# A change to a kernel

A Trainium2 kernel in raw Bass. Each change is traced through the code before it is run; then its result is given, and at the end why.

## The inputs

From the reference program:

~~~python
kernel_name = 'mk_gnn_resnorm_d2_gnn_r8_3a8b81'
~~~

The reference program's inputs, by name, type and shape:

~~~text
x: float32 [1250, 512]
src: int32 [21250]
dst: int32 [21250]
edge_attr_20: float32 [21250, 20]
edge_attr_3: float32 [21250, 3]
edge_weight: float32 [21250]
L0_gnn_Ws_self: float32 [3, 512, 512]
L0_gnn_Ws_neigh: float32 [3, 512, 512]
L0_gnn_bs: float32 [3, 512]
L1_gnn_W_in2f_s: float32 [128, 128]
L1_gnn_W_in2f_v: float32 [128, 128]
L1_gnn_Wf1: float32 [20, 128]
L1_gnn_bf1: float32 [128]
L1_gnn_Wf2: float32 [128, 768]
L1_gnn_bf2: float32 [768]
L1_gnn_W1_s: float32 [256, 128]
L1_gnn_W1_v: float32 [256, 128]
L1_gnn_W2_s: float32 [128, 128]
L1_gnn_W2_v: float32 [128, 128]
~~~

## The kernel

This version passes the check below. Parts that the changes do not touch are left out, as marked.

~~~python
from contextlib import ExitStack
import concourse.bass as bass
from concourse import mybir
F32 = mybir.dt.float32
F32R = mybir.dt.float32r
BF16 = mybir.dt.bfloat16
I32 = mybir.dt.int32
I16 = mybir.dt.int16
ALU = mybir.AluOpType
ACT = mybir.ActivationFunctionType
AX = mybir.AxisListType
P = 128
LN_EPS = 1e-5
PI = 3.141592653589793
Y0 = (1.0 / (4.0 * PI)) ** 0.5
Y1 = (3.0 / (4.0 * PI)) ** 0.5
REC = 32
C_ONE, C_CUT, C_DIR, C_DST, C_OWN = 20, 21, 22, 25, 26
NF = C_ONE + 1
M_SCALED, M_SA, M_SB, M_VA, M_ALL = 0, 1, 2, 3, 6
N_SUMS = 8
def plan(n_nodes, n_edges):
    nb = -(-n_nodes // P)
    gt = 4
    gsz = gt * P
    groups = (n_edges + nb * (gsz - 1)) // gsz
    groups += 1 - groups % 2
    ep = max(k for k in range(1, P + 1) if n_edges % k == 0)
    return nb, gt, gsz, groups, ep, n_edges // ep
def over_groups(engine, groups, body):
    body(0, 0)
    body(1, 1)
    with engine.Fori(0, (groups - 5) // 2, 1) as i:
        body(2 * i + 2, 0)
        body(2 * i + 3, 1)
    body(groups - 3, 0)
    body(groups - 2, 1)
    body(groups - 1, 0)
def gnn_resnorm(nc, x, src, dst, edge_f, edge_r, edge_w, ws_self, ws_neigh, bs,
                w_in_s, w_in_v, wf1, bf1, w_f2, bf2, w1_s, w1_v, w2_s, w2_v, out):
    N, D = x.shape
    E = src.shape[0]
    LAYERS = ws_self.shape[0]
    C = w_in_s.shape[0]
    K = D // P
    NB, GT, GSZ, G, EP, ET = plan(N, E)
    T = G * GT
    NP = NB * P
    TAIL = N - (NB - 1) * P
    SH = GSZ.bit_length() - 1
    SLICES = [(s, min(s + 512, NP)) for s in range(0, NP, 512)]
    ST = 5
    assert C == P and D == 4 * P and ET % (2 * ST) == 0 and GSZ == 1 << SH and LAYERS == 3
    slots = nc.dram_tensor("edge_slots", (P * T, REC), F32, kind="Internal").ap()
    table = nc.dram_tensor("node_rows", (NP, D), F32, kind="Internal").ap()
    with ExitStack() as ctx:
        def sb(name, shape, dt=F32):
            return ctx.enter_context(nc.sbuf_tensor(name, shape, dt))
        def sem(name):
            return ctx.enter_context(nc.semaphore(name))
        def at(offset, name, shape, dt=F32):
            return nc.alloc_sbuf_tensor_at(name, shape, dt, offset=offset)
        ps = ctx.enter_context(nc.psum_tensor("ps", [P, 8, 512], F32))
        psf = ps[:, :, :].rearrange("p b n -> p (b n)")
        bias = sb("bias", [P, D])
        WIN = sb("WIN", [P, 2, P])
# ... lines 67 to 99 left out
        R_AT = -(-nc.sbuf_base // 64) * 64
        R_HT = R_AT + 4 * NB * NP
        R_G = R_HT + 8 * K * NP
        R_WS = R_G + 8 * NB * D
        R_WN = R_WS + 8 * K * D
        R_RAW = R_WN + 8 * K * D
        assert R_RAW + 4 * K * D + 4 * ET <= nc.sbuf_usable_end, (R_RAW + 4 * K * D + 4 * ET, nc.sbuf_usable_end)
        AT = at(R_AT, "AT", [P, NB * NP])
        AT_r = at(R_AT, "AT_r", [P, NB, NP], F32R)
        AT_rounded = AT_r[:, :, :].rearrange("p j n -> p (j n)")
        HT = at(R_HT, "HT", [P, 2, K, NP], F32R)
        S0 = at(R_HT + 4 * K * NP, "S0", [P, K, NP])
        GN = at(R_G, "GN", [P, 2, NB, D], F32R)
        Ws = at(R_WS, "Ws", [P, 2, K, D], F32R)
        Wn = at(R_WN, "Wn", [P, 2, K, D], F32R)
        raw = at(R_RAW, "raw", [P, K, D])
# ... lines 116 to 126 left out
        row_i = at(R_RAW + 4 * K * D, "row_i", [EP, ET], I32)[:, :]
        r_raw = ht[:, 0:3 * ET]
        r_sq = ht[:, 3 * ET:6 * ET]
        dst_i = ht[:, 6 * ET:7 * ET].bitcast(I32)
        src_i = ht[:, 7 * ET:8 * ET].bitcast(I32)
        w_raw = ht[:, 8 * ET:9 * ET]
        blk_i = ht[:, 9 * ET:10 * ET].bitcast(I32)
        blk_f = ht[:, 10 * ET:11 * ET]
        place_f = ht[:, 11 * ET:12 * ET]
        place_i = ht[:, 12 * ET:13 * ET].bitcast(I32)
        place_lo = ht[:, 13 * ET:14 * ET].bitcast(I32)
        place_hi = ht[:, 14 * ET:15 * ET].bitcast(I32)
        norm = ht[:, 15 * ET:18 * ET]
        SHARE = T // 4
        shares = (x_in[:, :, :].rearrange("p u n -> p (u n)")[:, 0:SHARE * REC],
                  tmp[:, :, :, :].rearrange("p a b n -> p (a b n)")[:, 0:SHARE * REC])
        oh_dst = at(R_WN, "oh_dst", [P, 4, NP], BF16)
        oh_own = at(R_WN + 8 * NP, "oh_own", [P, 4, P], BF16)
        DH = 5
        deg_hots = at(R_WN, "deg_hots", [EP, DH, NP], BF16)
        degrees = tmp[0:1, :, :, :].rearrange("p a b d -> p (a b d)")[:, 0:NP]
        NC = 1024
        counts_sb = x_in[:, :, :].rearrange("p u n -> p (u n)")
        X = at(R_WN, "X", [P, NB, D])
        XT = at(R_HT + 4 * K * NP, "XT", [P, K, NP])
        TAB = at(R_AT + 4 * K * NP, "TAB", [P, K, NP])
        NA = N_SUMS * P
        agg = at(R_AT, "agg", [P, NB * NA])
        o = R_AT + 4 * NB * NA
        WF = at(o, "WF", [P, 2, 4, P], F32R)
        W1 = at(o + 4096, "W1", [P, 2, 2, P])
# ... lines 158 to 185 left out
        hot = at(o, "hot", [P, 4, P], F32R)
        o += 16 * P
        dots = x_in[:, :, 0:3 * P].rearrange("p u (i f) -> p u i f", i=3)
        msg = at(R_G + 4 * T * REC, "msg", [P, 4, M_ALL, P])
        assert 4 * T * REC + 16 * M_ALL * P <= 8 * NB * D
        assert o <= R_G
        half_agg = NB * NA // 2
        assert half_agg == K * NP
        agg_t = at(R_HT, "agg_t", [P, 2, 8, P])
        sv = at(R_HT + 8192, "sv", [P, 2, 4, P])
        s_tmp = at(R_HT + 12288, "s_tmp", [P, 2, 3, P])
        s = {name: sem(name) for name in (
            "edges_loaded", "x_loaded_0", "x_loaded_1", "x_loaded_2", "x_loaded_3", "weights_loaded",
            "edge_weights_loaded", "raw_loaded", "bias_loaded", "w_hi", "w_split", "pads_written",
            "consts_made", "zeroed", "sort_step", "counts_ready", "blocks_known", "totals_ready", "edge_copied", "norm_sq",
            "norm_ready", "staged", "scattered_0", "scattered_1", "rec_loaded_0", "rec_loaded_1", "rec_split",
            "one_hots", "tile_summed", "block_added", "counts_copied", "counts_added", "deg_hots", "deg_summed", "deg_copied", "deg_ready", "inv_ready",
            "max_ready", "max_turned", "many_ready", "h_turned", "ht_hi", "ht_done", "g_ready", "g_hi",
            "g_done", "own_ready", "own_copied", "dense_ready", "mean_ready", "dense_step", "h_ready", "z_ready", "x_turned", "xt_copied", "var_ready", "std_ready", "x1_ready", "table_ready", "table_copied",
            "table_written", "prep", "staged_f", "f_turned", "ft_copied", "hid_ready",
            "hid_abs", "hid_exp", "hid_ln", "hid_done", "w_ready", "msg_ready", "dot_step", "dot_begun", "act_turns", "hid_full", "hid_hi", "vb_hi", "vb_lo", "rec_hi",
            "va_ready", "edges_summed", "agg_added", "agg_zeroed", "filter_prep", "idx_copied",
            "turns", "agg_turned", "agg_copied", "s_ready", "s_step", "v_copied", "sv_ready", "o_ready",
            "z_step", "out_ready", "written")}
        gathered = [[sem(f"gathered_{h}_{k}") for k in range(GT)] for h in range(2)]
        block = ctx.enter_context(nc.Block())
        def atleast(eng, semaphore, value):
            if not isinstance(value, int) or value > 0:
                eng.wait_ge(semaphore, value)
        class Chain:
            def __init__(self, eng, semaphore):
                self.eng, self.semaphore, self.n = eng, semaphore, 0
            def __call__(self, instruction):
                instruction.then_inc(self.semaphore, 1)
                self.n += 1
                self.eng.wait_ge(self.semaphore, self.n)
        PREPARED = 11
        SORTED = 24
        HALVES = ET // ST
        @block.sync
        def _(sp):
            sp.dma_start(dst_i, dst.rearrange("(p t) -> p t", p=EP)).then_inc(s["edges_loaded"], 16)
# ... lines 228 to 230 left out
            sp.dma_start(f_raw, edge_f.rearrange("(p t) c -> p (t c)", p=EP)).then_inc(s["edges_loaded"], 16)
            sp.dma_start(raw[:, :, :], ws_neigh[0, :, :].rearrange("(k p) n -> p k n", p=P)).then_inc(s["raw_loaded"], 16)
            def load_x(b, load):
                n = P if b < NB - 1 else TAIL
                sp.dma_start(x_in[0:n, load % 4, :], x[b * P:b * P + n, :]).then_inc(s[f"x_loaded_{load % 4}"], 16)
# ... lines 236 to 240 left out
            for i in range(4):
                sp.dma_start(slot_rows[:, i * n:(i + 1) * n], pads[:, :]).then_inc(s["pads_written"], 16)
            sp.wait_ge(s["zeroed"], 3)
            for buf, w in ((WIN[:, 0, :], w_in_s), (WIN[:, 1, :], w_in_v), *((wf1_raw[q:q + NF - 1, :], wf1) for q in range(0, P, 32)),
                           *((wf1_raw[q + NF - 1:q + NF, :], bf1.rearrange("(a f) -> a f", a=1))
                             for q in range(0, P, 32))):
                sp.dma_start(buf, w).then_inc(s["weights_loaded"], 16)
            sp.dma_start(bias[:, :], bs[0:1, :].to_broadcast([P, D])).then_inc(s["bias_loaded"], 16)
            sp.wait_ge(s["w_split"], 1)
            sp.dma_start(raw[:, :, :], ws_self[0, :, :].rearrange("(k p) n -> p k n", p=P)).then_inc(s["raw_loaded"], 16)
            for b in range(4, NB):
                sp.wait_ge(s["h_turned"], b - 3)
                load_x(b, b)
            sp.wait_ge(s["scattered_0"], 16 * ST * (HALVES // 2))
            sp.wait_ge(s["scattered_1"], 16 * ST * (HALVES // 2))
            sp.wait_ge(s["h_turned"], NB)
            sp.wait_ge(s["deg_ready"], 1)
            for i in range(4):
                if i >= 2:
                    sp.wait_ge(s["rec_split"], 2 * (i - 1))
                sp.dma_start(shares[i % 2], slot_rows[:, i * SHARE * REC:(i + 1) * SHARE * REC]).then_inc(s[f"rec_loaded_{i % 2}"], 16)
            with sp.Fori(0, LAYERS - 1, 1) as i:
                for u, w in ((0, ws_neigh), (1, ws_self)):
                    sp.wait_ge(s["w_split"], 2 * i + 2 + u)
                    sp.dma_start(raw[:, :, :], w[bass.ds(i + 1, 1), :, :].rearrange("a (k p) n -> p (a k) n", p=P)
                                 ).then_inc(s["raw_loaded"], 16)
                sp.wait_ge(s["dense_step"], 2 * NB * i + 2 * NB)
                sp.dma_start(bias[:, :], bs[bass.ds(i + 1, 1), :].to_broadcast([P, D])).then_inc(s["bias_loaded"], 16)
            for b in range(4):
                load_x(b, NB + b)
            for b in range(4, NB):
                sp.wait_ge(s["z_ready"], b - 3)
                load_x(b, NB + b)
            sp.wait_ge(s["dense_ready"], LAYERS * NB)
            for buf, w in ((rec[:, :], slot_rows), (wf2_raw[:, :], w_f2),
                           (W1[:, 0, :, :], w1_s.rearrange("(f u) c -> f u c", u=2)),
# ... lines 277 to 292 left out
        def _(pool):
# ... lines 294 to 303 left out
                               pattern=[[1, P]], channel_multiplier=-1).then_inc(s["consts_made"], 1)
            pool.affine_select(out=sel3[:, :], in_=sel3[:, :], compare_op=ALU.not_equal, fill=1.0, base=0,
                               pattern=[[-1, 3]], channel_multiplier=1).then_inc(s["consts_made"], 1)
            pool.iota(iota_g[:, :, :], pattern=[[1, G], [0, NB]], base=0, channel_multiplier=0,
                      allow_small_or_imprecise_dtypes=True).then_inc(s["consts_made"], 1)
            pool.iota(iota_n[:, :], pattern=[[1, NP]], base=0, channel_multiplier=0).then_inc(s["consts_made"], 1)
            pool.wait_ge(s["pads_written"], 64)
            with pool.Fori(0, HALVES // 2, 1) as i:
                for h in range(2):
                    pool.wait_ge(s["staged"], 4 * i + 2 * h + 2)
                    pool.sem_inc(s["turns"], 1)
                    for k in range(ST):
                        pool.indirect_dma_start(
                            out=slots[:, :], out_offset=bass.IndirectOffsetOnAxis(ap=stage_idx[:, h, k:k + 1], axis=0),
                            in_=stage[:, h, k, :], in_offset=None).then_inc(s[f"scattered_{h}"], 16)
            pool.wait_ge(s["blocks_known"], 1)
            pool.wait_ge(s["many_ready"], 1)
            pool.wait_ge(s["prep"], 1)
            def add_counts(g, h, counts):
                pool.wait_ge(s["counts_copied"], g + 1)
                atleast(pool, s["counts_added"], g)
                pool.sem_inc(s["turns"], 1)
                b = nc.gpsimd.value_load(group_block[0:1, bass.ds(g, 1)], min_val=0, max_val=NB - 1)
                a = counts[:, bass.ds(b * NP, NC)]
                pool.tensor_tensor(a, a.bitcast(F32), counts_sb[:, h * NC:(h + 1) * NC], ALU.add).then_inc(s["counts_added"], 1)
            too_many = nc.gpsimd.value_load(many[0:1, 0:1], min_val=0, max_val=1)
            with pool.If(too_many):
                over_groups(pool, G, lambda g, h: add_counts(g, h, AT))
            with pool.Else():
                over_groups(pool, G, lambda g, h: add_counts(g, h, AT_rounded))
            pool.wait_ge(s["rec_split"], 9)
            def copy_index(g, h):
                atleast(pool, s["msg_ready"], 16 * (g - 1))
                pool.tensor_copy(gather_idx[:, h, :], dst_idx[:, bass.ds(g * GT, GT)]).then_inc(s["idx_copied"], 1)
                pool.wait_ge(s["idx_copied"], g + 1)
                pool.sem_inc(s["turns"], 1)
            def gather(h, k):
                pool.indirect_dma_start(
                    out=rows[:, h, k, :], out_offset=None, in_=table[:, :],
                    in_offset=bass.IndirectOffsetOnAxis(ap=gather_idx[:, h, k:k + 1], axis=0),
                ).then_inc(gathered[h][k], 16)
            def edge_group(g, h):
                left = G - 1 - g if isinstance(g, int) else G
                if left >= 1:
                    copy_index(g + 1, 1 - h)
# ... lines 349 to 361 left out
            def split_features(g):
                pool.tensor_tensor(rec_f[:, :, 2:4, 0:NF],
                                   rec[:, bass.ds(g * GT * REC, GT * REC)].rearrange("p (k u c) -> p k u c", u=1, c=REC)
                                   [:, :, :, 0:NF].to_broadcast([P, GT, 2, NF]),
                                   rec_hi[:, :, :].rearrange("p k (u c) -> p k u c", u=1).bitcast(F32)
                                   .to_broadcast([P, GT, 2, NF]), ALU.subtract).then_inc(s["staged_f"], 1)
            def split_hidden(g, h):
                pool.wait_ge(s["hid_hi"], g + 1)
                pool.tensor_tensor(hid[:, h, 1, :], h_full, hid[:, h, 0, :].bitcast(F32), ALU.subtract
                                   ).then_inc(s["hid_done"], 1)
            pool.wait_ge(s["dense_ready"], LAYERS * NB)
            pool.memset(agg[:, 0:half_agg], 0.0).then_inc(s["agg_zeroed"], 1)
            pool.wait_ge(s["rec_hi"], 1)
            split_features(0)
# ... lines 376 to 385 left out
        def _(act):
# ... lines 387 to 392 left out
            act.wait_ge(s["norm_sq"], 1)
            act.activation(norm[:, 0:ET], norm[:, ET:2 * ET], ACT.Sqrt).then_inc(s["norm_ready"], 1)
            act.preload_act_table_set("natural_log_exp_and_others")
            def w_hi(w, n):
                act.wait_ge(s["raw_loaded"], 16 * (n + 1))
                act.activation(w[:, 0, :, :], raw[:, :, :], ACT.Copy).then_inc(s["w_hi"], 1)
            def ht_hi(b, done):
                act.wait_ge(s["h_turned"], done + 1)
                act.activation(HT[:, 0, :, b * P:(b + 1) * P], ps[:, b % 2, :].rearrange("p (k n) -> p k n", k=K),
                               ACT.Copy).then_inc(s["ht_hi"], 1)
            def g_hi(b, done):
                act.wait_ge(s["g_ready"], done + 1)
                act.activation(GN[:, 0, b, :], ps[:, 2 + b % 2, :], ACT.Copy).then_inc(s["g_hi"], 1)
            w_hi(Wn, 0)
            act.wait_ge(s["sort_step"], SORTED)
            def copy_own(b):
                act.wait_ge(s["own_ready"], b + 1)
                act.activation(S0[:, :, b * P:(b + 1) * P], ps[:, 2 + b % 2, :].rearrange("p (k n) -> p k n", k=K),
                               ACT.Copy).then_inc(s["own_copied"], 1)
# ... lines 412 to 418 left out
            act.wait_ge(s["deg_summed"], ET)
            act.activation(degrees, psf[0:1, 2048:2048 + NP], ACT.Copy).then_inc(s["deg_copied"], 1)
            def copy_counts(g, h):
                act.wait_ge(s["tile_summed"], GT * (g + 1))
                atleast(act, s["counts_added"], g - 1)
                act.activation(counts_sb[:, h * NC:(h + 1) * NC], psf[:, 1536 * h:1536 * h + NC], ACT.Copy
                               ).then_inc(s["counts_copied"], 1)
            act.wait_ge(s["rec_split"], 9)
            over_groups(act, G, copy_counts)
            act.wait_ge(s["tile_summed"], T)
# ... lines 429 to 442 left out
            def stage_features(g):
                atleast(act, s["f_turned"], g)
                atleast(act, s["staged_f"], g)
                act.activation(rec_hi[:, :, :],
                               rec[:, bass.ds(g * GT * REC, GT * REC)].rearrange("p (k c) -> p k c", c=REC)[:, :, 0:NF],
                               ACT.Copy).then_inc(s["rec_hi"], 1)
                act.wait_ge(s["rec_hi"], 2 * g + 1)
                act.activation(rec_f[:, :, 0:2, 0:NF], rec_hi[:, :, :].rearrange("p k (u c) -> p k u c", u=1)
                               .bitcast(F32).to_broadcast([P, GT, 2, NF]), ACT.Copy).then_inc(s["rec_hi"], 1)
            for b in range(NB + 1):
# ... lines 453 to 456 left out
                if b == NB:
                    act.wait_ge(s["edge_weights_loaded"], 16 * 7)
                    act.wait_ge(s["filter_prep"], 7)
                    stage_features(0)
                if b >= 1:
# ... lines 462 to 465 left out
            def copy_features(g):
                act.wait_ge(s["f_turned"], g + 1)
                atleast(act, s["hid_ready"], g)
                act.activation(f_t, ps[:, 0, :], ACT.Copy).then_inc(s["ft_copied"], 1)
            def hid_1(g):
                act.wait_ge(s["hid_ready"], g + 1)
                act.activation(h_abs, ps[:, 1, :].rearrange("p (u f) -> p u f", f=P), ACT.Abs).then_inc(s["hid_abs"], 1)
                act.wait_ge(s["hid_abs"], g + 1)
                act.activation(h_exp.rearrange("p (u f) -> p u f", f=P), h_abs, ACT.Exp, scale=-1.0).then_inc(s["hid_exp"], 1)
            def hid_2(g):
                act.wait_ge(s["hid_exp"], g + 1)
                act.activation(h_ln, h_exp, ACT.Ln, bias=half[:, :], scale=0.5).then_inc(s["hid_ln"], 1)
            def hid_hi(g, h):
                act.wait_ge(s["hid_full"], g + 1)
                atleast(act, s["w_ready"], GT * (g - 1))
                act.activation(hid[:, h, 0, :], h_full, ACT.Copy).then_inc(s["hid_hi"], 1)
            def gathered_all(g, h):
                return 16 * (g // 2 + 1) if isinstance(g, int) else 8 * g + (16 if h == 0 else 8)
            def begin_dot(g, h, k):
                n = g * GT + k
                act.wait_ge(gathered[h][k], gathered_all(g, h))
                act.sem_inc(s["act_turns"], 1)
                act.activation(dots[:, k, 0, :], rows[:, h, k, P:2 * P], ACT.Copy,
                               scale=rec[:, bass.ds(n * REC + C_DIR, 1)]).then_inc(s["dot_begun"], 1)
            def direct(g, h, k):
                n = g * GT + k
                act.wait_ge(s["msg_ready"], 4 * n + 2)
                act.activation(vb_hi[:, k, :, :], vb[:, k, :, :], ACT.Copy).then_inc(s["vb_hi"], 1)
                for i in range(3):
                    act.activation(msg[:, k, M_VA + i, :], msg[:, k, M_SCALED, :], ACT.Copy,
                                   scale=rec[:, bass.ds(n * REC + C_DIR + i, 1)]).then_inc(s["va_ready"], 1)
            def group(g, h):
                left = G - 1 - g if isinstance(g, int) else G
# ... lines 499 to 528 left out
            def copy_agg(b):
                act.wait_ge(s["agg_turned"], b + 1)
                if b >= 2:
                    act.wait_ge(s["s_ready"], b - 1)
                for u in range(2):
                    act.activation(agg_t[:, b % 2, 4 * u:4 * u + 4, :],
                                   ps[:, u, :].rearrange("p (m n) -> p m n", m=4), ACT.Copy).then_inc(s["agg_copied"], 1)
# ... lines 536 to 554 left out
        def _(dve):
            v = nc.vector
            v.memset(pads[:, :], 0.0).then_inc(s["zeroed"], 1)
            dve.wait_ge(s["zeroed"], 1)
            v.memset(pads[:, :].rearrange("p (t c) -> p t c", c=REC)[:, :, C_OWN], -1.0).then_inc(s["zeroed"], 1)
            v.memset(wf1_raw[:, :], 0.0).then_inc(s["zeroed"], 1)
            v.memset(ones[:, :], 1.0).then_inc(s["zeroed"], 1)
# ... lines 562 to 566 left out
            v.memset(er[:, :, C_ONE], 1.0).then_inc(s["zeroed"], 1)
            v.memset(er[:, :, C_OWN + 1:REC], 0.0).then_inc(s["zeroed"], 1)
            step = Chain(dve, s["sort_step"])
            step(v.memset(all_ones, 1.0))
# ... lines 571 to 582 left out
            counts = small[0:EP, 0, :]
            v.tensor_tensor(counts, bucket_end[:, 1:NB + 1], bucket_end[:, 0:NB], ALU.subtract).then_inc(s["counts_ready"], 1)
            r3 = lambda a: a.rearrange("p (t c) -> p t c", c=3)
            step(v.tensor_tensor(r_sq, r_raw, r_raw, ALU.mult))
# ... lines 587 to 607 left out
            step(v.scalar_tensor_tensor(out=row_i, in0=place_lo, scalar=float(T), in1=place_hi,
                                        op0=ALU.mult, op1=ALU.add))
            dve.wait_ge(s["norm_ready"], 1)
            step(v.reciprocal(norm[:, 2 * ET:3 * ET], norm[:, 0:ET]))
            step(v.tensor_tensor(er[:, :, C_DIR:C_DIR + 3], r3(r_raw),
# ... lines 613 to 616 left out
            def w_lo(w, n):
                dve.wait_ge(s["w_hi"], n + 1)
                v.tensor_tensor(w[:, 1, :, :], raw[:, :, :], w[:, 0, :, :].bitcast(F32), ALU.subtract).then_inc(s["w_split"], 1)
            def ht_lo(b, u, done):
                dve.wait_ge(s["ht_hi"], done + 1)
                v.tensor_tensor(HT[:, 1, :, bass.ds(b * P, P)], ps[:, u, :].rearrange("p (k n) -> p k n", k=K),
                                HT[:, 0, :, bass.ds(b * P, P)].bitcast(F32), ALU.subtract).then_inc(s["ht_done"], 1)
            def g_lo(b, u, done):
                dve.wait_ge(s["g_hi"], done + 1)
                v.tensor_tensor(GN[:, 1, bass.ds(b, 1), :], ps[:, 2 + u:3 + u, :],
                                GN[:, 0, bass.ds(b, 1), :].bitcast(F32), ALU.subtract).then_inc(s["g_done"], 1)
            def stage_edges(i, h):
                atleast(dve, s[f"scattered_{h}"], 16 * ST * i)
                v.tensor_copy(stage[:, h, :, :].rearrange("p k c -> p (k c)"),
                              E_rec[:, bass.ds((i * 2 + h) * (ST * REC), ST * REC)]).then_inc(s["staged"], 1)
                v.tensor_copy(stage_idx[:, h, :], row_i[:, bass.ds((i * 2 + h) * ST, ST)]).then_inc(s["staged"], 1)
            stage_edges(0, 0)
            stage_edges(0, 1)
# ... lines 635 to 643 left out
            PER = ET // left // DH * DH
            def degree_hots(t, k):
                atleast(dve, s["deg_summed"], t - DH + 1)
                v.tensor_scalar(deg_hots[:, k % DH, :], iota_n[0:EP, :], E_rec[:, bass.ds(t * REC + C_DST, 1)], None,
                                ALU.is_equal).then_inc(s["deg_hots"], 1)
# ... lines 649 to 658 left out
            for k in range(left * PER, ET):
                degree_hots(k, k)
            dve.wait_ge(s["deg_ready"], 1)
            step(v.tensor_scalar(small[:, 8, :], ps[:, 7, 0:NB], 1.0, None, ALU.max))
            v.reciprocal(inv_deg[:, :], small[:, 8, :]).then_inc(s["inv_ready"], 1)
            v.tensor_reduce(small[:, 9, 0:1], small[:, 8, :], axis=AX.X, op=ALU.max).then_inc(s["max_ready"], 1)
            dve.wait_ge(s["max_turned"], 1)
            step(v.tensor_reduce(degree_row[:, :], ps[0:1, 6, 0:P], axis=AX.X, op=ALU.max))
            v.tensor_scalar(many[:, :], degree_row[:, :], 4096.0, None, ALU.is_gt).then_inc(s["many_ready"], 1)
            step(v.tensor_tensor(iota_g[:, :, :], iota_g[:, :, :],
                                 g_end[0:1, :].rearrange("p (a b) -> p a b", a=1).to_broadcast([1, G, NB]), ALU.is_ge))
            step(v.tensor_reduce(blocks_before[:, :], iota_g[:, :, :], axis=AX.X, op=ALU.add))
            v.tensor_scalar(group_block[:, :], blocks_before[:, :], float(NB - 1), None, ALU.min).then_inc(s["blocks_known"], 1)
            dve.wait_ge(s["blocks_known"], 1)
            assert NB <= 16
            step(v.scalar_tensor_tensor(out=pair_block[:, 0:G - 1], in0=group_block[:, 1:G], scalar=16.0,
                                        in1=group_block[:, 0:G - 1], op0=ALU.mult, op1=ALU.add))
            dve.wait_ge(s["many_ready"], 1)
            too_many = v.value_load(many[0:1, 0:1], min_val=0, max_val=1)
            with v.If(too_many):
                v.memset(AT[:, :], 0.0).then_inc(s["prep"], 1)
            with v.Else():
                v.memset(AT_rounded.bitcast(F32), 0.0).then_inc(s["prep"], 1)
            dve.wait_ge(s["scattered_0"], 16 * ST * (HALVES // 2))
            dve.wait_ge(s["scattered_1"], 16 * ST * (HALVES // 2))
            for i in range(4):
                sh = shares[i % 2].rearrange("p (t c) -> p t c", c=REC)
                dve.wait_ge(s[f"rec_loaded_{i % 2}"], 16 * (i // 2 + 1))
                v.tensor_copy(dst_f[:, i * SHARE:(i + 1) * SHARE], sh[:, :, C_DST]).then_inc(s["rec_split"], 1)
                v.tensor_copy(own_f[:, i * SHARE:(i + 1) * SHARE], sh[:, :, C_OWN]).then_inc(s["rec_split"], 1)
            dve.wait_ge(s["rec_split"], 8)
            v.tensor_copy(dst_idx[:, :], dst_f[:, :]).then_inc(s["rec_split"], 1)
            dve.wait_ge(s["prep"], 1)
            dve.wait_ge(s["g_ready"], NB)
            def one_hots(g):
                for k in range(GT):
                    t = g * GT + k
                    atleast(dve, s["tile_summed"], t - 3)
                    v.tensor_scalar(oh_dst[:, k % 4, :], iota_n[:, :], dst_f[:, bass.ds(t, 1)], None,
                                    ALU.is_equal).then_inc(s["one_hots"], 1)
                    v.tensor_scalar(oh_own[:, k % 4, :], iota_n[:, 0:P], own_f[:, bass.ds(t, 1)], None,
                                    ALU.is_equal).then_inc(s["one_hots"], 1)
            def add_block(g, h, counts):
                dve.wait_ge(s["tile_summed"], GT * (g + 1))
                atleast(dve, s["block_added"], g)
                b = v.value_load(group_block[0:1, bass.ds(g, 1)], min_val=0, max_val=NB - 1)
                a = counts[:, bass.ds(b * NP + NC, NP - NC)]
                v.tensor_tensor(a, a.bitcast(F32), psf[:, 1536 * h + NC:1536 * h + NP], ALU.add).then_inc(s["block_added"], 1)
            def count_group(g, h, counts):
                one_hots(g)
                if not (isinstance(g, int) and g == 0):
                    add_block(g - 1, 1 - h, counts)
# ... lines 711 to 718 left out
            def combine(l, b):
                dve.wait_ge(s["bias_loaded"], 16 * l + 16)
                dve.wait_ge(s["dense_ready"], l * NB + b + 1)
                pd = 4 + 2 * (b % 2)
                v.scalar_tensor_tensor(out=tmp[:, b % 2, 0, :], in0=ps[:, pd + 1, :], scalar=inv_deg[:, b:b + 1],
                                       in1=bias[:, :], op0=ALU.mult, op1=ALU.add).then_inc(s["dense_step"], 1)
                dve.wait_ge(s["dense_step"], l * (2 * NB) + 2 * b + 1)
                blocks = lambda a: a.rearrange("p (k n) -> p k n", k=K)
                own = S0[:, :, b * P:(b + 1) * P] if isinstance(l, int) and l == 0 else blocks(ps[:, pd, :])
                v.tensor_tensor(blocks(tmp[:, b % 2, 1, :]), blocks(tmp[:, b % 2, 0, :]), own, ALU.add
                                ).then_inc(s["dense_step"], 1)
            dve.wait_ge(s["weights_loaded"], 160)
            c = C ** -0.5
            v.tensor_scalar(WIN[:, :, :], WIN[:, :, :], c, None, ALU.mult).then_inc(s["prep"], 1)
            for i in range(LAYERS - 1):
                w_lo(Wn, 2 * i + 2)
# ... lines 735 to 756 left out
            for b in range(NB):
                v.tensor_scalar(X[:, b, :], X[:, b, :], mv[:, b, 0:1], rstd[:, 2, b:b + 1], ALU.subtract, ALU.mult
                                ).then_inc(s["x1_ready"], 1)
            v.memset(rec_f[:, :, :, :], 0.0).then_inc(s["filter_prep"], 1)
            v.tensor_copy(wf1_part[:, 0, :], wf1_raw[:, :]).then_inc(s["filter_prep"], 1)
            dve.wait_ge(s["filter_prep"], 2)
            v.tensor_tensor(wf1_part[:, 1, :], wf1_raw[:, :], wf1_part[:, 0, :].bitcast(F32), ALU.subtract
                            ).then_inc(s["filter_prep"], 1)
            dve.wait_ge(s["filter_prep"], 3)
            for q in range(4):
                v.tensor_copy(WF1[32 * q:32 * q + 32, :], wf1_part[32 * q:32 * q + 32, q % 2, :].bitcast(F32)
                              ).then_inc(s["filter_prep"], 1)
            dve.wait_ge(s["edge_weights_loaded"], 16 * 7)
            pair = lambda a, lo: a[:, lo:lo + 2 * P].rearrange("p (f u) -> p u f", u=2)
            k3 = 3.0 ** -0.5
            for j, (lo, u, scale) in enumerate(((2 * P, 0, Y1), (0, 0, Y0), (0, 1, Y1 * k3), (2 * P, 1, Y0))):
                v.tensor_scalar(wf2[:, j, :], pair(wf2_raw, lo)[:, u, :], scale, None, ALU.mult).then_inc(s["prep"], 1)
                step(v.tensor_scalar(bf_perm[:, j, :], pair(bf_raw, lo)[:, u, :], scale, None, ALU.mult))
            bfp = bf_perm.rearrange("p j f -> p (j f)")
# ... lines 776 to 782 left out
            v.scalar_tensor_tensor(out=bf3[:, :], in0=bf_rest[:, 1, :], scalar=sel3[:, 2:3], in1=bf_rest[:, 0, :],
                                   op0=ALU.mult, op1=ALU.add).then_inc(s["prep"], 1)
            for wt, scale in ((W1[:, :, :, :], (2 * C) ** -0.5), (W2[:, :, :], c)):
                v.tensor_scalar(wt, wt, scale, None, ALU.mult).then_inc(s["prep"], 1)
            dve.wait_ge(s["prep"], 9)
            v.tensor_copy(WF[:, 0, :, :], wf2[:, :, :]).then_inc(s["prep"], 1)
            dve.wait_ge(s["prep"], 10)
            v.tensor_tensor(WF[:, 1, :, :], wf2[:, :, :], WF[:, 0, :, :].bitcast(F32), ALU.subtract).then_inc(s["prep"], 1)
            def finish_hidden(g):
                dve.wait_ge(s["hid_ln"], g + 1)
                atleast(dve, s["hid_hi"], g)
                atleast(dve, s["hid_done"], g)
                v.scalar_tensor_tensor(out=h_full, in0=ps[:, 1, :], scalar=0.0, in1=h_ln,
                                       op0=ALU.max, op1=ALU.add).then_inc(s["hid_full"], 1)
            finish_hidden(0)
            dve.wait_ge(s["table_written"], 16 * NB)
            v.memset(agg[:, half_agg:], 0.0).then_inc(s["agg_zeroed"], 1)
            dve.wait_ge(s["agg_zeroed"], 2)
            dve.wait_ge(s["x1_ready"], NB)
            def messages(g, h, k):
# ... lines 803 to 829 left out
            def add_sums(g, h):
                dve.wait_ge(s["edges_summed"], GT * (g + 1))
                atleast(dve, s["agg_added"], g)
                if isinstance(g, int):
                    b = v.value_load(group_block[0:1, g:g + 1], min_val=0, max_val=NB - 1)
                elif h == 1:
                    two["blocks"] = v.value_load(pair_block[0:1, bass.ds(g, 1)], min_val=0, max_val=17 * (NB - 1))
                    b = (two["blocks"] & 15).with_bounds(min_val=0, max_val=NB - 1)
                else:
                    b = (two["blocks"] >> 4).with_bounds(min_val=0, max_val=NB - 1)
                a = agg[:, bass.ds(b * NA, NA)]
                v.tensor_tensor(a, a, psf[:, (4 + 2 * h) * 512:(6 + 2 * h) * 512], ALU.add).then_inc(s["agg_added"], 1)
            def edge_group(g, h):
                is_first = isinstance(g, int) and g == 0
                is_last = isinstance(g, int) and g == G - 1
                messages(g, h, 0)
                messages(g, h, 1)
                if not is_last:
                    finish_hidden(g + 1)
                messages(g, h, 2)
                if not is_first:
                    add_sums(g - 1, 1 - h)
                messages(g, h, 3)
            over_groups(v, G, edge_group)
            add_sums(G - 1, (G - 1) % 2)
            def softplus(b):
                dve.wait_ge(s["s_step"], 3 * b + 3)
                dve.wait_ge(s["v_copied"], b + 1)
                if b >= 2:
                    dve.wait_ge(s["o_ready"], b - 1)
                v.scalar_tensor_tensor(out=sv[:, b % 2, 0, :], in0=ps[:, 2 + b % 2, 0:P], scalar=0.0,
                                       in1=s_tmp[:, b % 2, 2, :], op0=ALU.max, op1=ALU.add).then_inc(s["sv_ready"], 1)
            def residual(b):
                dve.wait_ge(s["o_ready"], b + 1)
                po = ps[:, 4 + b % 2, :]
                n = b * 4
                v.tensor_tensor(X[:, b, 0:P], X[:, b, 0:P], po[:, 0:P], ALU.add).then_inc(s["z_step"], 1)
                xv = X[:, b, P:].rearrange("p (f i) -> p i f", i=3)
                v.tensor_tensor(xv, xv, po[:, P:].rearrange("p (i f) -> p i f", i=3), ALU.add).then_inc(s["z_step"], 1)
                dve.wait_ge(s["z_step"], n + 2)
                v.bn_stats(stats[:, b, :], X[:, b, :]).then_inc(s["z_step"], 1)
                dve.wait_ge(s["z_step"], n + 3)
                v.bn_aggr(mv[:, b, :], stats[:, b, :]).then_inc(s["z_step"], 1)
# ... lines 873 to 885 left out
        def _(pe):
# ... lines 887 to 891 left out
            mm(ps[0:EP, 7, 0:NB], lower[0:EP, 0:EP], counts, start=True, stop=True)
            mm(ps[:, 7, 16:16 + NB], ones[0:EP, :], counts, start=True, stop=True).then_inc(s["totals_ready"], 1)
            def turn(source, b, ready):
                for f, a in enumerate(source):
                    last = nc.tensor.transpose(ps[:, b % 2, f * P:(f + 1) * P], a, ident[:, :])
                last.then_inc(s[ready], 1)
            split = ((0, 0), (0, 1), (1, 0))
            def rows_times(bank, b, w):
                for j, (x_part, w_part) in enumerate(split):
                    for f in range(K):
                        last = mm(ps[:, bank, :], HT[:, x_part, f, b * P:(b + 1) * P], w[:, w_part, f, :],
                                  start=(j == 0 and f == 0), stop=(j == 2 and f == K - 1))
                return last
            def times_neighbours(b, done):
                pe.wait_ge(s["ht_done"], done + 1)
                atleast(pe, s["g_done"], done - 1)
                rows_times(2 + b % 2, b, Wn).then_inc(s["g_ready"], 1)
            def times_own(b):
                pe.wait_ge(s["w_split"], 2)
                atleast(pe, s["own_copied"], b - 1)
                rows_times(2 + b % 2, b, Ws).then_inc(s["own_ready"], 1)
            pe.wait_ge(s["w_split"], 1)
            for b in range(NB + 1):
                if b < NB:
# ... lines 916 to 920 left out
            def sum_degrees(t, k, first, last):
                pe.wait_ge(s["deg_hots"], t + 1)
                for a, z in SLICES:
                    done = mm(psf[0:1, 2048 + a:2048 + z], ones_bf[0:EP, 0:1], deg_hots[:, k, a:z], start=first, stop=last)
                done.then_inc(s["deg_summed"], 1)
            def some_degrees(first, end):
                with pe.Fori(first, end, 1) as i:
                    for k in range(DH):
                        sum_degrees(i * DH + k, k, False, False)
# ... lines 930 to 940 left out
            for b in range(NB):
                last = mm(ps[:, 7, b:b + 1], degrees[:, b * P:(b + 1) * P], ones[0:1, 0:1], start=True, stop=True)
            last.then_inc(s["deg_ready"], 1)
            pe.wait_ge(s["max_ready"], 1)
            nc.tensor.transpose(ps[0:1, 6, 0:P], small[:, 9, 0:1], ident[:, :]).then_inc(s["max_turned"], 1)
            pe.wait_ge(s["g_done"], NB)
            def count_group(g, h):
                atleast(pe, s["block_added"], g - 1)
                atleast(pe, s["counts_copied"], g - 1)
                for k in range(GT):
                    pe.wait_ge(s["one_hots"], 2 * GT * g + 2 * k + 2)
                    for a, z in SLICES:
                        last = mm(psf[:, 1536 * h + a:1536 * h + z], oh_own[:, k % 4, :], oh_dst[:, k % 4, a:z],
                                  start=(k == 0), stop=(k == GT - 1))
                    last.then_inc(s["tile_summed"], 1)
            over_groups(pe, G, count_group)
            pe.wait_ge(s["many_ready"], 1)
            pe.wait_ge(s["block_added"], G)
            pe.wait_ge(s["counts_added"], G)
# ... lines 960 to 974 left out
            def dense_block(l, b):
                atleast(pe, s["dense_step"], l * (2 * NB) + (2 * b - 2 if b >= 2 else 0))
                if l == 0:
                    mean_block(5 + 2 * (b % 2), b, "dense_ready")
                else:
                    mean_block(5 + 2 * (b % 2), b, "mean_ready")
                    rows_times(4 + 2 * (b % 2), b, Ws).then_inc(s["dense_ready"], 1)
            pe.wait_ge(s["w_split"], 2)
            for i in range(LAYERS - 1):
                def turn_relu(b):
                    pe.wait_ge(s["h_ready"], NB * i + b + 1)
                    pe.wait_ge(s["ht_done"], NB * i + NB + b - 1)
                    turn([tmp[:, b % 2, 0, f * P:(f + 1) * P] for f in range(K)], b, "h_turned")
                pe.wait_ge(s["g_done"], NB * i + NB)
                pe.wait_ge(s["w_split"], 2 * i + 2)
                for b in range(NB):
                    dense_block(i, b)
                    if b >= 1:
                        turn_relu(b - 1)
                turn_relu(NB - 1)
                pe.wait_ge(s["w_split"], 2 * i + 3)
                for b in range(NB):
                    times_neighbours(b, NB * i + NB + b)
            pe.wait_ge(s["g_done"], NB * LAYERS)
            pe.wait_ge(s["w_split"], 2 * LAYERS)
            for b in range(NB):
                dense_block(LAYERS - 1, b)
            pe.wait_ge(s["prep"], 2)
            for b in range(NB + 1):
                if b < NB:
# ... lines 1005 to 1015 left out
            def turn_features(g):
                pe.wait_ge(s["rec_hi"], 2 * g + 2)
                pe.wait_ge(s["staged_f"], g + 1)
                atleast(pe, s["ft_copied"], g)
                for k in range(GT):
                    last = nc.tensor.transpose(ps[:, 0, k * P:(k + 1) * P],
                                               rec_f[:, k, :, :].rearrange("p u c -> p (u c)"), ident[:, :])
                last.then_inc(s["f_turned"], 1)
            def hidden(g):
                pe.wait_ge(s["ft_copied"], g + 1)
                atleast(pe, s["hid_full"], g)
                mm(ps[:, 1, :], WF1[:, :], f_t, start=True, stop=True).then_inc(s["hid_ready"], 1)
            def weights(g, h, k):
                if k == 0:
                    pe.wait_ge(s["hid_done"], g + 1)
                mm(ps[:, 2 + k % 2, :], ones3[:, :], bf3[:, :], start=True, stop=False)
                for j, (h_part, w_part) in enumerate(split):
                    last = mm(ps[:, 2 + k % 2, :], hid[:, h, h_part, k * P:(k + 1) * P], WF[:, w_part, :, :],
                              start=False, stop=(j == 2))
                last.then_inc(s["w_ready"], 1)
            def sums(g, h, k):
                n = g * GT + k
                pe.wait_ge(s["va_ready"], 3 * n + 3)
                if k == 0:
                    atleast(pe, s["agg_added"], g - 1)
# ... lines 1041 to 1048 left out
                mm(ps[:, bank + 1, P:], own, vb_lo[:, k, :, :], start=False, stop=last_k,
                   skip_group_check=True).then_inc(s["edges_summed"], 1)
            def edge_group(g, h):
                left = G - 1 - g if isinstance(g, int) else G
# ... lines 1053 to 1066 left out
            pe.wait_ge(s["table_copied"], NB)
            pe.wait_ge(s["filter_prep"], 7)
            turn_features(0)
            hidden(0)
# ... lines 1071 to 1079 left out
            def turn_agg(b):
                if b >= 1:
                    pe.wait_ge(s["agg_copied"], 2 * b)
                for m in range(8):
                    last = nc.tensor.transpose(ps[:, m // 4, (m % 4) * P:(m % 4 + 1) * P], ag[:, b, m, :], ident[:, :])
                last.then_inc(s["agg_turned"], 1)
            def mix(b):
                pe.wait_ge(s["agg_copied"], 2 * b + 2)
                if b >= 2:
                    pe.wait_ge(s["sv_ready"], b - 1)
                a = agg_t[:, b % 2, :, :]
                pb = ps[:, 2 + b % 2, :]
                mm(pb[:, 0:P], W1[:, 0, 0, :], a[:, 0, :], start=True, stop=False)
                mm(pb[:, 0:P], W1[:, 0, 1, :], a[:, 1, :], start=False, stop=True)
                mm(pb[:, P:], W1[:, 1, 0, :], a[:, 2:5, :], start=True, stop=False)
                mm(pb[:, P:], W1[:, 1, 1, :], a[:, 5:8, :], start=False, stop=True).then_inc(s["s_ready"], 1)
            def project(b):
                pe.wait_ge(s["sv_ready"], b + 1)
                if b >= 2:
                    pe.wait_ge(s["z_step"], 4 * (b - 1))
                for m in range(4):
                    last = mm(ps[:, 4 + b % 2, m * P:(m + 1) * P], sv[:, b % 2, m, :], W2[:, min(m, 1), :],
                              start=True, stop=True)
                last.then_inc(s["o_ready"], 1)
# ... lines 1104 to 1111 left out
INS = ("x", "src", "dst", "edge_attr_20", "edge_attr_3", "edge_weight",
# ... lines 1113 to 1115 left out
def kernel(**inputs):
# ... lines 1117 to 1121 left out
    for name in INS:
        a = np.ascontiguousarray(inputs[name])
        arrays[f"in_{name}"] = a
        args.append(nc.dram_tensor(f"in_{name}", a.shape, mybir.dt.from_np(a.dtype), kind="ExternalInput").ap())
    shape = inputs["x"].shape
    out = nc.dram_tensor("out", shape, F32, kind="ExternalOutput").ap()
# ... lines 1128 to 1131 left out
~~~

## The check

Each version is built for the chip and then run in the instruction-level simulator with its race detector on. The run must end, and the outputs must be finite and agree with the reference within bounds. A version can fail by a data race, a semaphore race, a deadlock, NaN or inf, wrong values, a read of memory that it has not written, or a refusal by the build. The simulator fills memory that was never written with NaN and refuses most reads of bytes that still belong to an earlier tile.

## Change 1, to the kernel above

~~~diff
--- before.py
+++ after.py
@@ -139,6 +139,7 @@
         norm = ht[:, 15 * ET:18 * ET]
         SHARE = T // 4
         shares = (x_in[:, :, :].rearrange("p u n -> p (u n)")[:, 0:SHARE * REC],
+                  raw[:, :, :].rearrange("p k n -> p (k n)")[:, 0:SHARE * REC],
                   tmp[:, :, :, :].rearrange("p a b n -> p (a b n)")[:, 0:SHARE * REC])
         oh_dst = at(R_WN, "oh_dst", [P, 4, NP], BF16)
         oh_own = at(R_WN + 8 * NP, "oh_own", [P, 4, P], BF16)
@@ -198,17 +199,19 @@
             "edges_loaded", "x_loaded_0", "x_loaded_1", "x_loaded_2", "x_loaded_3", "weights_loaded",
             "edge_weights_loaded", "raw_loaded", "bias_loaded", "w_hi", "w_split", "pads_written",
             "consts_made", "zeroed", "sort_step", "counts_ready", "blocks_known", "totals_ready", "edge_copied", "norm_sq",
-            "norm_ready", "staged", "scattered_0", "scattered_1", "rec_loaded_0", "rec_loaded_1", "rec_split",
+            "norm_ready", "staged", "scattered_0", "scattered_1", "rec_loaded_0", "rec_loaded_1", "rec_loaded_2", "rec_split",
             "one_hots", "tile_summed", "block_added", "counts_copied", "counts_added", "deg_hots", "deg_summed", "deg_copied", "deg_ready", "inv_ready",
             "max_ready", "max_turned", "many_ready", "h_turned", "ht_hi", "ht_done", "g_ready", "g_hi",
             "g_done", "own_ready", "own_copied", "dense_ready", "mean_ready", "dense_step", "h_ready", "z_ready", "x_turned", "xt_copied", "var_ready", "std_ready", "x1_ready", "table_ready", "table_copied",
             "table_written", "prep", "staged_f", "f_turned", "ft_copied", "hid_ready",
             "hid_abs", "hid_exp", "hid_ln", "hid_done", "w_ready", "msg_ready", "dot_step", "dot_begun", "act_turns", "hid_full", "hid_hi", "vb_hi", "vb_lo", "rec_hi",
-            "va_ready", "edges_summed", "agg_added", "agg_zeroed", "filter_prep", "idx_copied",
+            "va_ready", "edges_summed", "agg_added", "agg_zeroed", "at_zeroed", "filter_prep", "idx_copied",
             "turns", "agg_turned", "agg_copied", "s_ready", "s_step", "v_copied", "sv_ready", "o_ready",
             "z_step", "out_ready", "written")}
         gathered = [[sem(f"gathered_{h}_{k}") for k in range(GT)] for h in range(2)]
         block = ctx.enter_context(nc.Block())
+        def at_columns(counts, a, z):
+            return counts.rearrange("p (j n) -> p j n", j=NB)[:, :, a:z]
         def atleast(eng, semaphore, value):
             if not isinstance(value, int) or value > 0:
                 eng.wait_ge(semaphore, value)
@@ -254,11 +257,13 @@
             sp.wait_ge(s["scattered_0"], 16 * ST * (HALVES // 2))
             sp.wait_ge(s["scattered_1"], 16 * ST * (HALVES // 2))
             sp.wait_ge(s["h_turned"], NB)
-            sp.wait_ge(s["deg_ready"], 1)
+            sp.wait_ge(s["w_split"], 2)
             for i in range(4):
-                if i >= 2:
-                    sp.wait_ge(s["rec_split"], 2 * (i - 1))
-                sp.dma_start(shares[i % 2], slot_rows[:, i * SHARE * REC:(i + 1) * SHARE * REC]).then_inc(s[f"rec_loaded_{i % 2}"], 16)
+                if i == 2:
+                    sp.wait_ge(s["deg_ready"], 1)
+                if i == 3:
+                    sp.wait_ge(s["rec_split"], 2)
+                sp.dma_start(shares[i % 3], slot_rows[:, i * SHARE * REC:(i + 1) * SHARE * REC]).then_inc(s[f"rec_loaded_{i % 3}"], 16)
             with sp.Fori(0, LAYERS - 1, 1) as i:
                 for u, w in ((0, ws_neigh), (1, ws_self)):
                     sp.wait_ge(s["w_split"], 2 * i + 2 + u)
@@ -316,9 +321,8 @@
                         pool.indirect_dma_start(
                             out=slots[:, :], out_offset=bass.IndirectOffsetOnAxis(ap=stage_idx[:, h, k:k + 1], axis=0),
                             in_=stage[:, h, k, :], in_offset=None).then_inc(s[f"scattered_{h}"], 16)
+            pool.wait_ge(s["many_ready"], 1)
             pool.wait_ge(s["blocks_known"], 1)
-            pool.wait_ge(s["many_ready"], 1)
-            pool.wait_ge(s["prep"], 1)
             def add_counts(g, h, counts):
                 pool.wait_ge(s["counts_copied"], g + 1)
                 atleast(pool, s["counts_added"], g)
@@ -328,8 +332,12 @@
                 pool.tensor_tensor(a, a.bitcast(F32), counts_sb[:, h * NC:(h + 1) * NC], ALU.add).then_inc(s["counts_added"], 1)
             too_many = nc.gpsimd.value_load(many[0:1, 0:1], min_val=0, max_val=1)
             with pool.If(too_many):
+                pool.memset(at_columns(AT[:, :], 0, NC), 0.0).then_inc(s["at_zeroed"], 1)
+                pool.wait_ge(s["at_zeroed"], 1)
                 over_groups(pool, G, lambda g, h: add_counts(g, h, AT))
             with pool.Else():
+                pool.memset(at_columns(AT_rounded, 0, NC).bitcast(F32), 0.0).then_inc(s["at_zeroed"], 1)
+                pool.wait_ge(s["at_zeroed"], 1)
                 over_groups(pool, G, lambda g, h: add_counts(g, h, AT_rounded))
             pool.wait_ge(s["rec_split"], 9)
             def copy_index(g, h):
@@ -676,14 +684,14 @@
             dve.wait_ge(s["many_ready"], 1)
             too_many = v.value_load(many[0:1, 0:1], min_val=0, max_val=1)
             with v.If(too_many):
-                v.memset(AT[:, :], 0.0).then_inc(s["prep"], 1)
+                v.memset(at_columns(AT[:, :], NC, NP), 0.0).then_inc(s["prep"], 1)
             with v.Else():
-                v.memset(AT_rounded.bitcast(F32), 0.0).then_inc(s["prep"], 1)
+                v.memset(at_columns(AT_rounded, NC, NP).bitcast(F32), 0.0).then_inc(s["prep"], 1)
             dve.wait_ge(s["scattered_0"], 16 * ST * (HALVES // 2))
             dve.wait_ge(s["scattered_1"], 16 * ST * (HALVES // 2))
             for i in range(4):
-                sh = shares[i % 2].rearrange("p (t c) -> p t c", c=REC)
-                dve.wait_ge(s[f"rec_loaded_{i % 2}"], 16 * (i // 2 + 1))
+                sh = shares[i % 3].rearrange("p (t c) -> p t c", c=REC)
+                dve.wait_ge(s[f"rec_loaded_{i % 3}"], 16 * (i // 3 + 1))
                 v.tensor_copy(dst_f[:, i * SHARE:(i + 1) * SHARE], sh[:, :, C_DST]).then_inc(s["rec_split"], 1)
                 v.tensor_copy(own_f[:, i * SHARE:(i + 1) * SHARE], sh[:, :, C_OWN]).then_inc(s["rec_split"], 1)
             dve.wait_ge(s["rec_split"], 8)
~~~

### Trace

1. The hunks in order.
 - `shares` grows from two buffers to three: `x_in`, `raw` (new), `tmp`.
 - Semaphores `rec_loaded_2` and `at_zeroed` are added, and a helper `at_columns(counts, a, z)` views `[P, NB*NP]` as `[P, NB, z-a]`.
 - Sync: `wait_ge(s["deg_ready"], 1)` before the share loads becomes `wait_ge(s["w_split"], 2)`. The wait on `deg_ready` moves to i == 2, and `rec_split >= 2` is waited on at i == 3 only. Buffers and semaphores are indexed `i % 3`.
 - Pool: the waits on `many_ready` and `blocks_known` swap, and the wait on `prep >= 1` goes.
 - Pool, both branches: a memset of columns 0..NC of every block of AT, with an increment of and a wait on `at_zeroed`.
 - Vector: the memset of AT shrinks to columns NC..NP, and the share reads use `i % 3`.

2. Size of the new buffer. T = 4·G, so SHARE = G and one share takes 32·G floats per partition. `raw` is `[P, K, D]` with K = 4 and D = 512, which is 2048 floats. `counts_sb` takes 2·1024 floats of `x_in`, and share 0 already fits in `x_in[:, 4, 512]`, also 2048 floats. `tmp` holds the third share as it held the second. The sizes fit, and `row_i` starts at `R_RAW + 4 * K * D`, just past `raw`. No space is added.

3. Semaphore counts for the loads. Trips: i=0 to `x_in` with `rec_loaded_0` → 16; i=1 to `raw` with `rec_loaded_1` → 16; i=2 to `tmp` with `rec_loaded_2` → 16; i=3 to `x_in` with `rec_loaded_0` → 32. Vector waits for `16 * (i // 3 + 1)`: 16, 16, 16, 32. Could increments of loads 0 and 3 mix on `rec_loaded_0`? Load 3 is issued after `rec_split >= 2`, which the two copies of share 0 produce, and they come after `rec_loaded_0 >= 16`. The mix is excluded, and the same wait protects `x_in` from being overwritten early.

4. Share 2 in `tmp`. `degrees` is a view of `tmp`, written by Scalar and read by PE matmuls that end in `last.then_inc(s["deg_ready"], 1)`. Sync waits for `deg_ready >= 1` at i == 2, before this DMA. Share 0 no longer waits on it, but it goes into `x_in`, whose x tiles are consumed once `h_turned >= NB`, still waited on.

5. Share 1 in `raw`, earlier content. `raw` receives `ws_neigh[0]`, then `ws_self[0]` after `w_split >= 1`. Its readers are `w_hi` (Scalar) and `w_lo` (Vector). `w_lo` waits for `w_hi >= n + 1` and then increments `w_split`, so `w_split >= 2` means both readers of the second weight are done. The load of share 1 is therefore ordered after the earlier users of `raw`.

6. Share 1 in `raw`, later content. After the four loads Sync enters `with sp.Fori(0, LAYERS - 1, 1) as i:`. At i = 0, u = 0 it does `sp.wait_ge(s["w_split"], 2 * i + 2 + u)`, which is `w_split >= 2`. Then it issues `sp.dma_start(raw[:, :, :], w[bass.ds(i + 1, 1), ...])`, the load of `ws_neigh[1]`. That threshold was already met by the new wait before the share loads, so it holds nothing back.
 What else orders this DMA after Vector's reads of share 1? Those are the two `v.tensor_copy(...)` of i = 1, taking C_DST and C_OWN from `shares[1]`, and they raise `rec_split` from 2 to 3 and 4. Sync's only wait on `rec_split` is `>= 2`, met by share 0. It waits on no value of 3 or 4, nor on `rec_loaded_1`. `deg_ready`, the scatters and `h_turned` all lie before Vector's reads of the shares. So the write of `ws_neigh[1]` over all of `raw` and Vector's reads of it at i = 1 have no ordering.

7. The same place, write against write. Load 1 (`slot_rows` into `raw`) and the weight load into `raw` both come from Sync. The Trainium skill's DMA page states that two DMAs through the same queue are not ordered in completion; a wait on the first one's semaphore is needed. Sync never waits for `rec_loaded_1 >= 16`, and no Vector step it waits on follows that count: `rec_split >= 2` depends only on `rec_loaded_0`. These two writes are unordered as well.
 Before the change the overwrite was harmless, because the shares lay in `x_in` and `tmp` and `raw` was free from `w_split = 2` on.

8. Pool's memset of AT. Does it race with Vector's memset or `add_block`? Pool touches columns 0..1024 of each block and Vector touches NC..NP, and `add_block` uses `b * NP + NC` onward. These are disjoint. Pool's `add_counts` uses `b * NP .. b * NP + NC`, after `at_zeroed >= 1`. The memset spans partitions by dim 0 and writes SBUF, legal for Pool. Removing `prep >= 1` loses only the order against Vector's zeroing, now of other columns.

9. Readers of AT. PE waits for `block_added >= G` and `counts_added >= G`; the first of each follows its own engine's memset. Vector still waits for `prep >= 1` before its adds. Both branches zero under the name their adds use. Whether scratch in the left-out aliases at R_AT is still live when Pool starts its memset cannot be read fully. Pool waits for `many_ready`, which Vector raises after the sort and degree work, and the printed lines show no conflict.

10. `value_load(many...)` on Pool follows `many_ready >= 1`, and `group_block` is covered by `blocks_known >= 1`. The swap of these waits is neutral, since both are monotone. No wait is added that depends on a later step of its own engine: `deg_ready` and `w_split = 2` need no share loads.

11. Weighing. Steps 3, 4, 5, 8, 9 and 10 close. Steps 6 and 7 leave the load of `ws_neigh[1]` into `raw` free against both the DMA of share 1 and Vector's copies out of it. The missing order is structural and exists on every schedule, even if the DMA latency often lets Vector finish reading first. The race detector should report this before any value is compared; without a report, spoiled `dst_f`/`own_f` would be the consequence. The forecast is a data race on `raw`.

Verdict before the run: it fails with a data race (chance of passing: 4 in 100).

### Result

The version failed with a data race.

~~~text
RaceCondition: Single-core race (core 0)
WRITE(raw_56) without proper synchronization with prior op READ(raw_56) which is DVE instruction #309, but this WRITE is only synchronized with DVE instructions through #308. The current op is SDMA packets on HWDGE queue of SP (qSPDynamicHW) engines 0,1,2,3,4,5,6,7,8,9,10,11,12,13,14,15 (#36 on engine 0).
Prior Instruction I-2487 : DVE TensorCopy wait:S[rec_loaded_1]>=16 out=[dt.float32@dst_f_set+51:[[204, 128], [1, 51]]] in=[dt.float32@raw_56_set+25:[[2048, 128], [32, 51]]]  update:S[rec_split]++1
Current Instruction I-163 :  SP DMACopy out=[dt.float32@raw_56_set:[[2048, 128], [512, 4], [1, 512]], R64[SP_bcreg0_lo:SP_bcreg0_hi]] in=[dt.float32@in_L0_gnn_Ws_neigh_set:R[SP_tmp_161][[512, 128], [65536, 4], [1, 512]], R64[SP_bcreg0_lo:SP_bcreg0_hi]] queue=qSPDynamicHW mode=Copy oob_is_err=True cce_op=AluOpType.bypass single_packet=False ant_dge_precooked=True  update:S[raw_loaded]+=16
~~~

## Trying a fix

Steps 6 and 7 found it: instruction I-163 is the `ws_neigh[0 + 1]` load over `raw`, and DVE #309 is the C_DST copy of share 1 (`dst_f` offset 51, `raw` offset 25). Sync must wait for `rec_split >= 4` after the loads; placed there, load 3 stays free of it.

~~~diff
--- before.py
+++ after.py
@@ -265,4 +265,5 @@
                     sp.wait_ge(s["rec_split"], 2)
                 sp.dma_start(shares[i % 3], slot_rows[:, i * SHARE * REC:(i + 1) * SHARE * REC]).then_inc(s[f"rec_loaded_{i % 3}"], 16)
+            sp.wait_ge(s["rec_split"], 4)
             with sp.Fori(0, LAYERS - 1, 1) as i:
                 for u, w in ((0, ws_neigh), (1, ws_self)):
~~~

The count 4 covers both copies out of `raw`. Those copies follow `rec_loaded_1 >= 16`, so the wait also orders share 1's write before the weight load. Increments 5 to 9 follow the counted four on Vector, and reaching 4 needs only loads 0 and 1, so neither a semaphore race nor a deadlock should arise. The remaining risk is a hidden second fault: aliases in left-out lines under `raw`, or under AT where Pool now zeroes earlier. Chance of passing: 87 in 100.

The patched version passed the check.

The patched version passed, so the check confirms that the added wait closes the reported race; it was not run on a chip. It cures the fault and keeps the three buffers and the split zeroing of AT. It gives up only the unsafe overlap of the `ws_neigh[1]` load with the DMA of share 1 and with Vector's copies of share 1; the copies of share 0 already came before that load, through the wait for `rec_split >= 2` at i == 3. The forecast's worry about aliases rested on left-out lines, and the check found no conflict there. The printed lines show no other place to mend.

## Why change 1 failed

The deciding rule comes from the message and the code: a write must be ordered after the reads of the same bytes. Before the change the shares lay in `x_in` and `tmp`, so `raw` was free once `w_split` reached 2. The old loop also waited for `rec_split >= 4` before its last share load, and so before the weight load. The change put share 1 into `raw` and left 2 as the highest count of `rec_split` that Sync waits for there. A chip can be harmed too (not run). Nothing in the code holds the weight load back until Vector has read share 1, and the Trainium skill's DMA page orders dependent transfers only by a completion semaphore, so weights could be read as destinations and owners.

The trace in hindsight. The trace's forecast was right, and step 6 decided it. Step 7's second fault, the two unordered DMA writes into `raw`, is real by the code, though the message does not report it. The patched version does not have it, since `rec_split >= 4` implies `rec_loaded_1 >= 16`. Step 9's doubt about earlier users of the bytes at R_AT rested partly on left-out lines; the patched version keeps Pool's memset and passed, so the simulator found no conflict there. Step 5 relied on the call of `w_lo` for the second weight, which is also left out.

To carry over. When a staging buffer is moved onto memory that a later DMA reloads, check that the reload is ordered after the last read of the new contents; a threshold that can be met before those contents are even loaded does not give that order.
